# A change to a kernel

A Trainium2 kernel in raw Bass. Each change is traced through the code before it is run; then its result is given, and at the end why.

## The inputs

From the reference program:

~~~python
kernel_name = 'mk_recurrent_d1_jaxref_r4_57a778'
~~~

The reference program's inputs, by name, type and shape:

~~~text
L0_attn_x: float32 [16, 512, 256]
L0_attn_ln0_w: float32 [256]
L0_attn_ln0_b: float32 [256]
L0_attn_ln1_w: float32 [256]
L0_attn_ln1_b: float32 [256]
L0_attn_ln2_w: float32 [256]
L0_attn_ln2_b: float32 [256]
L0_attn_time_decay: float32 [256]
L0_attn_time_first: float32 [256]
L0_attn_tmk: float32 [256]
L0_attn_tmv: float32 [256]
L0_attn_tmr: float32 [256]
L0_attn_Wk: float32 [256, 256]
L0_attn_Wv: float32 [256, 256]
L0_attn_Wr: float32 [256, 256]
L0_attn_Wo: float32 [256, 256]
L0_attn_cmk: float32 [256]
L0_attn_cmr: float32 [256]
L0_attn_Wfk: float32 [1024, 256]
L0_attn_Wfr: float32 [256, 256]
L0_attn_Wfv: float32 [256, 1024]
L0_ffn_Wg: float32 [256, 8]
L0_ffn_W1: float32 [8, 256, 512]
L0_ffn_W2: float32 [8, 512, 256]
~~~

## The kernel

This version passes the check below. Parts that the changes do not touch are left out, as marked.

~~~python
import math
from contextlib import ExitStack
import concourse.bass as bass
from concourse import mybir
F32 = mybir.dt.float32
I32 = mybir.dt.int32
F32R = mybir.dt.float32r
ALU = mybir.AluOpType
ACT = mybir.ActivationFunctionType
AX_X = mybir.AxisListType.X
ds = bass.ds
P = 128
ROUTER_ROUNDS = 3
# ... lines 14 to 20 left out
PARAMS = ["ln1_w", "ln1_b", "ln2_w", "ln2_b", "decay", "first", "tmk", "tmv", "tmr", "cmk", "cmr"]
class Steps:
    def __init__(self, eng, sem, per_run, run, waited):
        self.eng, self.sem, self.per_run, self.run, self.waited = eng, sem, per_run, run, waited
        self.k = 0
    def then(self, ins):
        ins.then_inc(self.sem, 1)
        self.k += 1
        return self.k
    def wait(self, k=None):
        self.eng.wait_ge(self.sem, self.run * self.per_run + (self.k if k is None else k))
        if not isinstance(self.run, int):
            self.eng.sem_inc(self.waited)
    def end(self):
        assert self.k == self.per_run, (self.k, self.per_run)
def rwkv_times_moe(nc, x, xT, vec, ln0_w, ln0_b, WkT, WvT, WrT, WoT, WfkT, WfrT, WfvT, Wg, W1, W2,
                   consts, tile_iota, token_ids, pad_rows, sorted_list, xs_rows, out):
    T, C = x.shape
    SEQ = 512
    NB = T // SEQ
    CH = C // P
    J = SEQ // P
    NTILE = T // P
    HID = WfkT.shape[1]
    HC = HID // P
    E, _, F = W1.shape
# ... lines 47 to 54 left out
    assert NB == 4 * (ROUTER_ROUNDS + 1) and BIT_ROUND == ROUTER_ROUNDS + 1 and NTILE % LT == 0
    with ExitStack() as ctx:
# ... lines 57 to 67 left out
        wk, wv, wr, wo = (planned(n, [P, CH, C]) for n in ("wk", "wv", "wr", "wo"))
        mix_hi, mix_lo = (planned(n, [P, CH, SEQ], F32R) for n in ("mix_hi", "mix_lo"))
        wfk_hi, wfk_lo = (planned(n, [P, CH, HID], F32R) for n in ("wfk_hi", "wfk_lo"))
# ... lines 71 to 76 left out
        vecs = sb("vecs", [P, CH, len(PARAMS)])
        V = {n: i for i, n in enumerate(PARAMS)}
        wneg = sb("wneg", [P, CH])
# ... lines 80 to 93 left out
        bnst0 = sb("bnst0", [P, J, 6])
        mv0 = sb("mv0", [P, J, 2])
# ... lines 96 to 124 left out
        x_in = part(J * C).rearrange("p (j c) -> p j c", j=J)
# ... lines 126 to 129 left out
        wfr = part(CH * C).rearrange("p (k n) -> p k n", k=CH)
        wfk = kf2.rearrange("p h t -> p (h t)")[:, 0:CH * HID].rearrange("p (k n) -> p k n", k=CH)
        wfv = part(HC * C).rearrange("p (k n) -> p k n", k=HC)
        xa = [desk[:, i * 1024:(i + 1) * 1024].rearrange("p (j c) -> p j c", j=J) for i in range(2)]
        xta = [desk[:, 2048 + i * 1024:3072 + i * 1024].rearrange("p (k t) -> p k t", k=CH) for i in range(2)]
# ... lines 135 to 141 left out
        logits, probs, work, pexp, selT, oneT, win, mask8 = (routing() for _ in range(8))
        small = routing(8 * NTILE)
        mvA = routing(2 * NTILE)
# ... lines 145 to 177 left out
        s_idx = sb("s_idx", [P, RING], I32)
        gate_of = [list_sb[:, t, 1:2].bitcast(F32) for t in range(NT)]
        norm_of = [list_sb[:, t, 2:4].bitcast(F32) for t in range(NT)]
        psT = ctx.enter_context(nc.psum_tensor("psT", [P, 2, 512], F32))
# ... lines 182 to 188 stand in the diff
        x_in x_out s_out fetched x0_ready scaled0 embedded moments_step ln1_stats cf1_ready hn1_ready tr1_done
        h1_ready mix1_step mix1_done mixr1_done proj_done kvr_ready wkv_step pre_done relu2_done exp_done att_done o_done
        state_done log_done gap_done past_done now_done
        x2_done ln2_step ln2_stats cf2_ready hn2_ready tr2_done h2_ready mix2_step mixk_done mixk_hi wfk_hi_done mix2_done mixr2_done
# ... lines 193 to 196 left out
        S = {n: sem(n) for n in names}
        def tile_row(b):
            return s_ring[:, ds((b & 3) * (J * C), J * C)]
        def wait_run(eng, s, value):
            eng.wait_ge(s, value)
            if not isinstance(value, int):
                eng.sem_inc(S["waited"])
# ... lines 204 to 206 left out
        y_ps = [psM[:, 2, 0:C], psR[:, 0:C], psKV[:, 0, 0:C], psKV[:, 1, 0:C]]
# ... lines 208 to 212 left out
        def _(sp):
            def load_tokens(n):
                if n >= 2:
                    sp.wait_ge(S["a_stats"], n - 1)
                sp.dma_start(xa[n % 2], xrows[:, n * J:(n + 1) * J, :]).then_inc(S[f"xa_in{n % 2}"], 16)
            def load_channels(n):
                if n >= 2:
                    sp.wait_ge(S["logits_done"], n - 1)
                sp.dma_start(xta[n % 2], xT_k[:, :, n * SEQ:(n + 1) * SEQ]).then_inc(S[f"xta_in{n % 2}"], 16)
            def load_weights(ready, *pairs):
                for w_sb, w_dram in pairs:
                    sp.dma_start(w_sb, w_dram.rearrange("(k p) n -> p k n", p=P)).then_inc(S[ready], 16)
            def load_x(b):
                sp.dma_start(x_in, xrows[:, ds(b * J, J), :]).then_inc(S["x_in"], 16)
            def copy_x(b):
                sp.dma_start(xs_store[:, ds(b * J, J), 0:C], xrows[:, ds(b * J, J), :]).then_inc(S["x_out"], 16)
            def x_free(b):
                wait_run(sp, S["embedded"], b)
            def store_s(b):
# ... lines 232 to 271 stand in the diff
                wait_run(sp, S["s_out"], (b - 3) * 16)
                load_x(b)
                store_s(b - 3)
                copy_x(b - 5)
            sp.wait_ge(S["routed"], 1)
            for e in range(E):
                sp.dma_start(w2_sb.rearrange("p (e k f) -> p e k f", e=E, k=FK)[:, e],
                             W2[e].rearrange("(k p) f -> p k f", p=P)).then_inc(S["w2_in"], 16)
            store_s(NB - 3)
            for b in range(NB - 5, NB):
                copy_x(b)
            sp.wait_ge(S["list_scattered"], 16 * NTILE)
            sp.dma_start(list_sb[:].rearrange("p n w -> p (n w)"),
                         sorted_list.rearrange("(p n) w -> p (n w)", p=P)).then_inc(S["list_in"], 16)
            sp.wait_ge(S["att_done"], CH * NB)
            for e in range(E):
                sp.dma_start(w1_sb.rearrange("p (e k f) -> p e k f", e=E, k=CH)[:, e],
                             W1[e].rearrange("(k p) f -> p k f", p=P)).then_inc(S["w1_in"], 16)
            store_s(NB - 2)
            store_s(NB - 1)
        @block.gpsimd
        def _(pool):
            pool.memset(minus_half[:], -0.5).then_inc(S["pool_const"], 1)
            pool.wait_ge(S["pool_const"], 1)
            mv = mvA.rearrange("p (n s) -> p n s", s=2)
            sv = small.rearrange("p (k n) -> p k n", n=NTILE)
            def norm_scales(g, first, last):
                st = Steps(pool, S["pow_ready"], 8, g, S["waited"])
                n = slice(first * J, (last + 1) * J)
                mean, var, half = mv[:, n, 0], mv[:, n, 1], minus_half[:, n]
                scale0, offset0, r, offset = stats0[:, n, 0], stats0[:, n, 1], info[:, n, 2], info[:, n, 3]
                pool.wait_ge(S["a_step"], 2 * last + 2)
                st.then(pool.tensor_scalar(sv[:, 0, n], var, EPS, 1.0, ALU.add, ALU.mult))
                st.wait()
                st.then(pool.tensor_tensor(r, sv[:, 0, n], half, ALU.pow))
                st.wait()
                pool.tensor_tensor(sv[:, 1, n], var, r, ALU.mult)
                st.then(pool.tensor_scalar(sv[:, 2, n], mean, -1.0, 0.0, ALU.mult, ALU.add))
                st.wait()
                st.then(pool.tensor_tensor(sv[:, 3, n], sv[:, 1, n], r, ALU.mult))
                st.wait()
                st.then(pool.tensor_scalar(sv[:, 4, n], sv[:, 3, n], EPS, 1.0, ALU.add, ALU.mult))
                st.wait()
                st.then(pool.tensor_tensor(sv[:, 5, n], sv[:, 4, n], half, ALU.pow))
                st.wait()
                st.then(pool.tensor_tensor(scale0, sv[:, 5, n], r, ALU.mult))
                st.wait()
                pool.tensor_tensor(offset0, sv[:, 2, n], scale0, ALU.mult)
                st.then(pool.tensor_tensor(offset, sv[:, 2, n], r, ALU.mult))
                st.end()
            def add_to_list(b, half):
                wait_run(pool, S["list_cur"], b - (LIST_ROUND - 1))
                if isinstance(b, int) and b == LIST_ROUND:
# ... lines 325 to 328 left out
            def rstd(b, stats, mv, lnw, cf, step, ready):
                st = Steps(pool, S[step], 2, b, S["waited"])
# ... lines 331 to 338 left out
            def rstd1(b):
                rstd(b, "ln1_stats", mv1, lnw1, cf1, "rstd1_step", "cf1_ready")
            def rstd2(b):
                rstd(b, "ln2_stats", mv2, lnw2, cf2, "rstd2_step", "cf2_ready")
# ... lines 343 to 347 left out
            def round_(b, listing=False, ahead=True):
                if ahead:
                    rstd1(b + 1)
                if listing:
                    add_to_list(b, 0)
                if not ahead:
                    add_to_list(b, 1)
                rstd2(b)
                if not ahead:
                    zero_rows()
                if listing and ahead:
                    add_to_list(b, 1)
# ... lines 360 to 368 stand in the diff
            with pool.Fori(LIST_ROUND + 1, NB - 1) as b:
                round_(b, listing=True)
            round_(NB - 1, listing=True, ahead=False)
            def gather(t, i, columns=slice(0, 2 * C), source=xs_rows[:, :]):
# ... lines 373 to 391 left out
            pool.wait_ge(S["s_out"], 16 * NB)
# ... lines 393 to 395 left out
                scatter(t, t % RING)
                if t + RING < TILES:
                    gather(t + RING, t % RING)
            for i in range(RING):
# ... lines 400 to 407 stand in the diff
                for j in range(J):
                    ins = act.activation(x_in[:, j], x_in[:, j], ACT.Identity,
                                         scale=stats_cur[:, j, 0:1], bias=stats_cur[:, j, 1:2])
                ins.then_inc(S["x0_ready"], 1)
# ... lines 412 to 418 left out
            def affine(b, tr_done, w, bias, ready):
                wait_run(act, S[tr_done], b + 1)
                for c in range(CH):
                    act.activation(hT[:, c, 1:SEQ + 1], psT[:, c, :], ACT.Identity,
                                   scale=vecs[:, c, V[w]:V[w] + 1], bias=vecs[:, c, V[bias]:V[bias] + 1]
                                   ).then_inc(S[ready], 1)
            def norm1(b):
                if not (isinstance(b, int) and b < 2):
                    wait_run(act, S["tr2_done"], b - 1)
                norm(b, cf1, "cf1_ready", "hn1_ready")
            def affine1(b):
                if not (isinstance(b, int) and b < 2):
                    wait_run(act, S["mixr2_done"], b - 1)
                affine(b, "tr1_done", "ln1_w", "ln1_b", "h1_ready")
            def norm2(b):
                if not (isinstance(b, int) and b == NB - 1):
                    wait_run(act, S["tr1_done"], b + 2)
                norm(b, cf2, "cf2_ready", "hn2_ready")
            def affine2(b):
                if not (isinstance(b, int) and b == NB - 1):
# ... lines 439 to 441 left out
            def take_kvr(b, lo, hi):
                if lo == 0 and not (isinstance(b, int) and b == 0):
                    wait_run(act, S["att_done"], 2 * b)
                for u in range(lo, hi):
                    act.wait_ge(S["proj_done"], b * (3 * CH) + (u + 1))
                    dst, src = kvs[:, u // CH, u % CH, :], psM[:, u % 3, :]
                    if u // CH == 2:
                        act.activation(dst, src, ACT.Tanh, scale=0.5).then_inc(S["kvr_ready"], 1)
                    else:
                        act.activation(dst, src, ACT.Copy).then_inc(S["kvr_ready"], 1)
            def exponents(b):
                for c in range(CH):
                    wait_run(act, S["pre_done"], b * CH + (c + 1))
                    act.activation(E2[:, c], qb[c], ACT.Relu, bias=wneg[:, c:c + 1]).then_inc(S["relu2_done"], 1)
            def exp_past(b):
                wait_run(act, S["pre_done"], b * CH + CH)
                act.activation(E1, E1, ACT.Exp).then_inc(S["exp_done"], 1)
# ... lines 459 to 464 stand in the diff
                    act.activation(lb[c][:, 1:SEQ + 1], lb[c][:, 1:SEQ + 1], ACT.Ln).then_inc(S["log_done"], 1)
            def shares(b):
                for c in range(CH):
                    wait_run(act, S["gap_done"], b * CH + (c + 1))
# ... lines 469 to 473 left out
            def split_mix(b, c):
                wait_run(act, S["mixk_done"], CH * b + (c + 1))
                act.activation(mix_hi[:, c], kx[:, c], ACT.Copy).then_inc(S["mixk_hi"], 1)
# ... lines 477 to 484 left out
            def sigmoid_fr(b):
                if not (isinstance(b, int) and b == 0):
# ... lines 487 to 492 left out
                for h in chunks:
                    relu(b, h)
            def squares(b, *chunks):
                for h in chunks:
# ... lines 497 to 502 stand in the diff
                        squares(b - 1, h)
                    relus(b - 1, 2)
                shares(b)
                if ffn:
                    relus(b - 1, 3, 4)
                    squares(b - 1, 2)
                    relus(b - 1, 5)
                if ahead:
                    norm1(b + 1)
                if ffn:
                    relus(b - 1, 6)
                    squares(b - 1, 3)
                    relus(b - 1, 7)
                    squares(b - 1, 4, 5, 6, 7)
                if softmax:
                    act.wait_ge(S["route_exp_in"], 1)
                    act.activation(probs, logits, ACT.Exp).then_inc(S["route_exp_out"], 1)
                if ahead:
# ... lines 521 to 528 stand in the diff
                    if further:
                        norm0(b + 2)
                affine2(b)
                if ahead:
                    exp_past(b + 1)
                    take_kvr(b + 1, 4, 5)
                    exponents(b + 1)
                split_mix(b, 0)
                split_mix(b, 1)
                if ahead:
# ... lines 539 to 548 stand in the diff
            exp_past(0)
            exponents(0)
# ... lines 551 to 557 stand in the diff
                round_(b)
            round_(NB - 2, further=False)
            round_(NB - 1, ahead=False)
            relus(NB - 1, 0, 1)
            for h in range(2, HC):
# ... lines 563 to 566 left out
            def xn(t, i, g):
                act.wait_ge(S[f"gathered{i}"], g * 16 + 16)
                if not (isinstance(t, int) and t < 2):
# ... lines 570 to 572 left out
            def take_xn(t, i):
                wait_run(act, S["turned"], t + 1)
                if not (isinstance(t, int) and t < 2):
                    wait_run(act, S["h_done"], t - 1)
                act.activation(xnT[t % 2].rearrange("p k t -> p (k t)"), psT[:, t % 2, 0:C], ACT.Copy
                               ).then_inc(S["xn_taken"], 1)
            def split_w2(e):
                n = slice(e * CH * F, (e + 1) * CH * F)
                act.activation(w2_hi[:, n], w2_sb[:, n], ACT.Copy).then_inc(S["w2_hi_done"], 1)
# ... lines 582 to 617 left out
        @block.tensor
        def _(pe):
            def router_weights():
                pe.wait_ge(S["wg_in"], 16)
                for k in range(CH):
# ... lines 623 to 639 stand in the diff
            def softmax(b, point):
                if point == 1:
                    pe.wait_ge(S["route_step"], R_PEXP)
                    for j in range(J):
                        ins = pe.transpose(psR[:, j * P:(j + 1) * P], pexp[:, j * P:(j + 1) * P], ident)
                    ins.then_inc(S["probs_turned"], 1)
                elif point >= 2:
                    sum_bit(b, point)
            def route(b, point):
                pe.wait_ge(S["route_step"], (R_COUNTS, R_SEL, R_ONEHOT, R_KEPT)[point])
                if point == 0:
                    pe.matmul(psR[:, 0:1], esum, tiny[:, 5:6], start=True, stop=True)
                    ins = pe.matmul(psR[:, 1:2], eprefix, tiny[:, 6:7], start=True, stop=True)
                elif point == 1:
                    for j in range(J):
                        ins = pe.transpose(psR[:, j * P:(j + 1) * P], oneT[:, j * P:(j + 1) * P], ident)
                elif point == 2:
                    ins = pe.matmul(psR[:], prefix, pexp, start=True, stop=True)
                else:
                    ins = pe.matmul(psR[:], ones, pexp, start=True, stop=True)
                ins.then_inc(S["route_pe"], 1)
            nothing = lambda b, point: None
# ... lines 662 to 667 left out
            def turn1(b):
                if not (isinstance(b, int) and b < 2):
                    wait_run(pe, S["h2_ready"], CH * b - CH)
                turn(b, "hn1_ready", "tr1_done")
            def turn2(b):
                wait_run(pe, S["h1_ready"], CH * b + 2 * CH) if not (isinstance(b, int) and b == NB - 1) else None
                turn(b, "hn2_ready", "tr2_done")
            def project(b, *ms):
                for m in ms:
# ... lines 677 to 681 left out
                    for c in range(CH):
# ... lines 683 to 685 left out
                        elif not (isinstance(b, int) and b == 0):
                            if u == 0:
                                wait_run(pe, S["kvr_ready"], b * (3 * CH))
                                if not (isinstance(b, int) and b == 1):
                                    wait_run(pe, S["sigf_done"], 2 * b - 2)
                            else:
                                wait_run(pe, S["x2_done"], b)
                        for k in range(CH):
                            ins = pe.matmul(psM[:, u % 3, :], w[:, k, c * P:(c + 1) * P], mixA[:, m, k, :],
                                            start=(k == 0), stop=(k == CH - 1))
# ... lines 696 to 702 stand in the diff
                    for c in range(CH):
                        ins = pe.matmul(psM[:, 1 + j // 2, (j % 2) * C:(j % 2 + 1) * C],
                                        att[:, c, j * P:(j + 1) * P], wo[:, c, :], start=(c == 0), stop=(c == CH - 1))
                ins.then_inc(S["o_done"], 1)
            def hidden(b, extra, rnd):
                wait_run(pe, S["mixk_hi"], CH * b + CH)
                for h in range(HC):
                    if h < 3:
                        if isinstance(b, int) and b == NB - 1:
# ... lines 712 to 718 left out
                    for k in range(CH):
                        pe.matmul(psM[:, h % 3, :], wfk_hi[:, k, n], mix_hi[:, k, :],
# ... lines 721 to 725 left out
                    for k in range(CH):
                        ins = pe.matmul(psM[:, h % 3, :], wfk_hi[:, k, n], mix_lo[:, k, :],
                                        start=False, stop=(k == CH - 1))
                    ins.then_inc(S["kf_done"], 1)
                    if h == 4:
                        extra(rnd, 0)
            def receptance(b):
                wait_run(pe, S["mixr2_done"], b + 1)
                for u in range(2):
                    pe.wait_ge(S["relu_done"], b * HC + (HC + u - 2))
                    for j in (2 * u, 2 * u + 1):
                        for k in range(CH):
                            ins = pe.matmul(psM[:, (HC + u) % 3, (j % 2) * C:(j % 2 + 1) * C],
                                            mixB_r[:, k, j * P:(j + 1) * P], wfr[:, k, :],
                                            start=(k == 0), stop=(k == CH - 1))
                    ins.then_inc(S["fr_done"], 1)
            def channel_out(b, j):
                if j == 0:
                    pe.wait_ge(S["sq_done"], b * HC + HC)
                    if not (isinstance(b, int) and b == 0):
                        wait_run(pe, S["s_mult"], b)
                for h in range(HC):
                    ins = pe.matmul(psKV[:, j // 2, (j % 2) * C:(j % 2 + 1) * C], kf2[:, h, j * P:(j + 1) * P],
                                    wfv[:, h, :], start=(h == 0), stop=(h == HC - 1))
                ins.then_inc(S["kv_done"], 1)
            def round_(b, extra, ffn=True, ahead=True):
                if ffn:
                    hidden(b - 1, extra, b)
                    receptance(b - 1)
                else:
                    extra(b, 0)
                if ahead:
                    turn1(b + 1)
                if ffn and ahead:
                    channel_out(b - 1, 0)
                project_out(b)
                if ffn and not ahead:
                    channel_out(b - 1, 0)
                extra(b, 1)
                if ahead:
                    project(b + 1, 0, 1)
                if ffn:
                    channel_out(b - 1, 1)
                turn2(b)
                extra(b, 2)
                if ahead:
                    project(b + 1, 2)
                if ffn:
                    channel_out(b - 1, 2)
                extra(b, 3)
                if ffn:
# ... lines 777 to 792 stand in the diff
                round_(b, sum_bit)
            round_(SELECT_ROUND, route)
            with pe.Fori(LIST_ROUND, NB - 1) as b:
                round_(b, nothing)
            round_(NB - 1, nothing, ahead=False)
# ... lines 798 to 801 left out
            def turn_x(t, i):
                wait_run(pe, S["xn_done"], t + 1)
                if not (isinstance(t, int) and t < 2):
# ... lines 805 to 808 left out
            def mlp_in(t, i):
                wait_run(pe, S["w1_taken"], t + 1)
                wait_run(pe, S["xn_taken"], t + 1)
                if not (isinstance(t, int) and t < 2):
# ... lines 813 to 820 left out
            def mlp_out(t, i):
                src = expert_at[0:1, t:t + 1] if isinstance(t, int) else expert_at[0:1, ds(t, 1)]
                w = pe.value_load(src, min_val=0, max_val=(E - 1) * FK * C)
# ... lines 824 to 830 left out
                for f in range(FK):
                    n = slice(f * P, (f + 1) * P)
                    pe.matmul(y_ps[t % 4], hT_hi[t % 3][:, n], w2_of(w2_hi, f)[:, ds(w, C)], start=(f == 0), stop=False)
                    pe.matmul(y_ps[t % 4], hT_hi[t % 3][:, n], w2_of(w2_lo, f)[:, ds(w, C)], start=False, stop=False)
                    ins = pe.matmul(y_ps[t % 4], hT_lo[t % 3][:, n], w2_of(w2_hi, f)[:, ds(w, C)],
# ... lines 836 to 855 left out
        def _(v):
# ... lines 857 to 861 left out
            ins.then_inc(S["columns_set"], 1)
            v.wait_ge(S["columns_set"], 1)
            def decay_parts():
                v.wait_ge(S["decay_exp"], 1)
# ... lines 866 to 906 stand in the diff
            over_e = lambda a: a.rearrange("p (t o) -> p t o", o=1).to_broadcast([P, NTILE, E])
            sm = lambda k: small[:, k * NTILE:(k + 1) * NTILE]
# ... lines 909 to 915 stand in the diff
                R.wait()
                R.then(v.memset(et(reset)[:, :, 0], 0.0))
                v.wait_ge(S["pow_ready"], 8 * (ROUTER_ROUNDS + 2))
                R.then(v.tensor_tensor(te(logits), te(logits), info[:, :, 2:3].to_broadcast([P, NTILE, E]), ALU.mult))
                R.wait()
                R.then(v.tensor_reduce(sm(6), te(logits), AX_X, ALU.max))
                R.wait()
                v.tensor_tensor(te(logits), te(logits), over_e(sm(6)), ALU.subtract).then_inc(S["route_exp_in"], 1)
# ... lines 924 to 933 left out
                assert R.k == R_PEXP, R.k
            def turned_probabilities():
                v.wait_ge(S["probs_turned"], 1)
                R.then(v.tensor_copy(selT, psR[:]))
# ... lines 938 to 943 stand in the diff
                if isinstance(b, int) and b == ROUTER_ROUNDS and point == 2:
                    st.then(v.memset(t_f, 0.0))
                    st.then(v.memset(bit.bitcast(I32), 1 << 29))
                else:
                    wait_run(v, S["bit_summed"], (b - BIT_ROUND) * 4 + bits)
                    v.tensor_scalar(bit.bitcast(I32), bit.bitcast(I32), 1, None, ALU.logical_shift_right)
                    st.then(v.scalar_tensor_tensor(kept, psR[:, 0:1], float(CAP), cand, ALU.is_ge, ALU.mult))
                    st.wait()
                    st.then(v.tensor_tensor(t_f, t_f, kept, ALU.max))
                st.wait()
                st.then(v.tensor_tensor(cand.bitcast(I32), t_f.bitcast(I32), bit.bitcast(I32), ALU.bitwise_or))
                st.wait()
                v.tensor_scalar(work, selT, cand, None, ALU.is_ge, ALU.add, accum_out=cnt).then_inc(S["bit_counted"], 1)
# ... lines 957 to 967 stand in the diff
            def count_ties():
                v.wait_ge(S["bit_summed"], 30)
                v.wait_ge(S["bit_counted"], 30)
                R.then(v.scalar_tensor_tensor(kept, psR[:, 0:1], float(CAP), cand, ALU.is_ge, ALU.mult))
# ... lines 972 to 979 left out
            def select():
                v.wait_ge(S["route_pe"], 1)
                R.then(v.tensor_scalar(tiny[:, 7:8], psR[:, 0:1], -1.0, float(CAP), ALU.mult, ALU.add))
                R.wait()
                R.then(v.tensor_tensor(tiny[:, 8:9], tiny[:, 7:8], psR[:, 1:2], ALU.subtract))
# ... lines 985 to 989 left out
            def choose():
                v.wait_ge(S["route_pe"], 2)
                R.then(v.tensor_copy(work.rearrange("p (t j e) -> p j t e", j=J, e=E),
                                     psR[:].rearrange("p (j t e) -> p j t e", j=J, e=E)))
# ... lines 994 to 1016 left out
            def keep_prefix():
                v.wait_ge(S["route_pe"], 3)
                R.then(v.tensor_copy(win, psR[:]))
                assert R.k == R_KEPT, R.k
            def place_tokens():
                v.wait_ge(S["route_pe"], 4)
                R.then(v.tensor_copy(et(logits), psR[:].rearrange("p (t e) -> p e t", e=E)))
                R.wait()
                R.then(v.tensor_tensor_scan(work, reset, logits, 0.0, ALU.mult, ALU.add))
# ... lines 1026 to 1038 left out
                R.then(v.tensor_tensor(work, work, logits, ALU.subtract))
# ... lines 1040 to 1069 left out
            def list_part(b):
                n = b - LIST_ROUND
                if not (isinstance(b, int) and b == LIST_ROUND):
                    wait_run(v, S["list_scattered"], n * (16 * LT))
                v.tensor_copy(place_cur[:], place[:, ds(n * LT, LT)])
                v.tensor_copy(info_cur[:].rearrange("p t w -> p (t w)"),
                              info[:].rearrange("p t w -> p (t w)")[:, ds(n * (4 * LT), 4 * LT)].bitcast(I32)
                              ).then_inc(S["list_cur"], 1)
            def listing(b, point):
                if point == 0:
                    list_part(b)
            def fetch(b):
                if not (isinstance(b, int) and b == 0):
                    wait_run(v, S["x0_ready"], b)
                v.tensor_copy(stats_cur[:].rearrange("p j s -> p (j s)"),
                              stats0[:].rearrange("p t s -> p (t s)")[:, ds(b * (2 * J), 2 * J)]
                              ).then_inc(S["fetched"], 1)
            def moments(b, mv, st, ready):
                xs = tile_row(b)
                for j in range(J):
                    ins = v.bn_stats(bnst[:, j], xs[:, j * C:(j + 1) * C])
# ... lines 1091 to 1095 left out
            def moments1(b):
                st = Steps(v, S["moments_step"], 1, b, S["waited"])
# ... lines 1098 to 1104 left out
            def mix(c, dst, m):
                return v.scalar_tensor_tensor(dst[:, c], dmix[:, c], vecs[:, c, V[m]:V[m] + 1],
                                              hT[:, c, 0:SEQ], ALU.mult, ALU.add)
            def mix1(b):
                if not (isinstance(b, int) and b < 2):
                    wait_run(v, S["mix2_done"], b - 1)
                st = Steps(v, S["mix1_step"], CH, b, S["waited"])
# ... lines 1112 to 1124 left out
            def mix2(b):
                st = Steps(v, S["mix2_step"], CH, b, S["waited"])
# ... lines 1127 to 1138 left out
            def wkv_start(b):
                st = Steps(v, S["wkv_step"], WKV_STEPS, b, S["waited"])
                for c in range(CH):
                    v.wait_ge(S["kvr_ready"], b * (3 * CH) + (c + 1))
                    st.then(v.tensor_tensor_scan(pp[c][:, 1:SEQ + 1], wneg[:, c:c + 1].to_broadcast([P, SEQ]),
# ... lines 1144 to 1147 left out
                for c in range(CH):
                    st.wait(3 + c)
                    v.tensor_scalar(E1[:, c], qb[c], wneg[:, c:c + 1], 0.0, ALU.add, ALU.min).then_inc(S["pre_done"], 1)
# ... lines 1151 to 1155 left out
            def wkv_gap(b):
                for c in range(CH):
                    wait_run(v, S["log_done"], b * CH + (c + 1))
                    v.tensor_tensor(qb[c], qb[c], lb[c][:, 0:SEQ], ALU.add).then_inc(S["gap_done"], 1)
            def wkv_mix(b):
                st = Steps(v, S["wkv_step"], WKV_STEPS, b, S["waited"])
# ... lines 1162 to 1192 left out
                if not (isinstance(b, int) and b == 0):
# ... lines 1194 to 1196 left out
                    v.scalar_tensor_tensor(att[:, c], r[:, c], 1.0, E2[:, c], ALU.add, ALU.mult
                                           ).then_inc(S["att_done"], 1)
                st.end()
            def wkv(b, extra, ahead, further):
# ... lines 1201 to 1209 stand in the diff
                    moments1(b + 1)
                if not (isinstance(b, int) and b < 2):
                    residual2(b - 2)
                else:
                    extra(b, 1)
                wkv_mix(b)
                if not (isinstance(b, int) and b < 2):
                    extra(b, 1)
                if ahead and further:
                    fetch(b + 2)
            def residual1(b):
                st = Steps(v, S["ln2_step"], 1, b, S["waited"])
# ... lines 1222 to 1237 left out
            def embed_scale(b):
                wait_run(v, S["x0_ready"], b + 1)
                if isinstance(b, int) and b == 0:
                    v.wait_ge(S["params_in"], 48)
                v.tensor_tensor(x_in, x_in, over_j(w0_bc), ALU.mult).then_inc(S["scaled0"], 1)
            def embed_shift(b):
                wait_run(v, S["scaled0"], b + 1)
                v.tensor_tensor(tile_row(b).rearrange("p (j c) -> p j c", j=J), x_in, over_j(b0_bc), ALU.add
# ... lines 1246 to 1250 left out
            def round_(b, extra, ffn=True, ahead=True, further=True):
                wkv(b, extra, ahead, further)
                if ahead:
                    mix1(b + 1)
                residual1(b)
                extra(b, 2)
                if ahead:
                    mix1_r(b + 1)
                    wkv_start(b + 1)
                else:
# ... lines 1261 to 1283 stand in the diff
                    v.wait_ge(S["pow_ready"], 24)
                round_(b, router_point)
            round_(ROUTER_ROUNDS, softmax)
            with v.Fori(BIT_ROUND, SELECT_ROUND) as b:
                round_(b, try_bit)
            round_(SELECT_ROUND, route)
            round_(LIST_ROUND, route)
            with v.Fori(LIST_ROUND + 1, NB - 2) as b:
                round_(b, listing)
            round_(NB - 2, listing, further=False)
            round_(NB - 1, listing, ahead=False, further=False)
            gate_out(NB - 2)
            residual2(NB - 2)
            def mlp_input(t, i):
                src = expert_at[0:1, t:t + 1] if isinstance(t, int) else expert_at[0:1, ds(t, 1)]
                w = v.value_load(src, min_val=0, max_val=(E - 1) * CH * F)
                if not (isinstance(t, int) and t < 2):
                    wait_run(v, S["h_done"], t - 1)
                v.tensor_copy(w1_t[t % 2].rearrange("p k f -> p (k f)"), w1_sb[:, ds(w, CH * F)]
# ... lines 1303 to 1317 left out
            def combine(t, i, g):
                st = Steps(v, S["combine_step"], 2, t, S["waited"])
                th = th_t[t % 4]
                wait_run(v, S["tanh_done"], t + 1)
                if isinstance(t, int) and t < RING:
# ... lines 1323 to 1330 left out
            def step(t, i, g):
                if not (isinstance(t, int) and t < RING):
# ... lines 1333 to 1349 left out
def kernel(**inputs):
# ... lines 1351 to 1355 left out
    T, C = x.shape
    E = a["L0_ffn_Wg"].shape[1]
    names = dict(ln1_w="ln1_w", ln1_b="ln1_b", ln2_w="ln2_w", ln2_b="ln2_b", decay="time_decay",
# ... lines 1359 to 1389 left out
~~~

## The check

Each version is built for the chip and then run in the instruction-level simulator with its race detector on. The run must end, and the outputs must be finite and agree with the reference within bounds. A version can fail by a data race, a semaphore race, a deadlock, NaN or inf, wrong values, a read of memory that it has not written, or a refusal by the build. The simulator fills memory that was never written with NaN and refuses most reads of bytes that still belong to an earlier tile.

## Change 1, to the kernel above

~~~diff
--- before.py
+++ after.py
@@ -182,7 +182,7 @@
         psM = ctx.enter_context(nc.psum_tensor("psM", [P, 3, 512], F32))
         psKV = ctx.enter_context(nc.psum_tensor("psKV", [P, 2, 512], F32))
         psR = ctx.enter_context(nc.psum_tensor("psR", [P, 512], F32))
-        names = """waited params_in ident_in consts_in xa_in0 xa_in1 xta_in0 xta_in1 weights_in proj_w_in wg_in halved
+        names = """waited params_in ident_in consts_in wo_in xa_in0 xa_in1 xta_in0 xta_in1 weights_in proj_w_in wg_in halved
         a_step a_stats logits_done logits_kept wg_mean wg_ready decay_exp pool_const columns_set
         var_ready pow_ready bit_step bit_counted bit_summed route_step route_pe route_exp_in route_exp_out
         probs_turned routed pads_out list_cur list_scattered list_in w1_in w2_in w2_hi_done w2_first_done w2_split
@@ -232,40 +232,55 @@
                 wait_run(sp, S["s_done"], b + 1)
                 sp.dma_start(xs_store[:, ds(b * J, J), C:2 * C],
                              tile_row(b).rearrange("p (j c) -> p j c", j=J)).then_inc(S["s_out"], 16)
-            load_tokens(0)
             sp.dma_start(x_in, xrows[:, 0:J, :]).then_inc(S["x_in"], 16)
-            load_tokens(1)
             sp.dma_start(cst[:], consts[:, 0:5 * P].rearrange("p (i q) -> p i q", i=5)).then_inc(S["ident_in"], 16)
             sp.dma_start(wg_sb.rearrange("p (k e) -> p k e", k=CH),
                          Wg.rearrange("(k p) e -> p k e", p=P)).then_inc(S["wg_in"], 16)
             sp.dma_start(vecs[:], vec.rearrange("(c p) n -> p c n", p=P)).then_inc(S["params_in"], 16)
             sp.dma_start(w0_bc[:], ln0_w.partition_broadcast(P)).then_inc(S["params_in"], 16)
             sp.dma_start(b0_bc[:], ln0_b.partition_broadcast(P)).then_inc(S["params_in"], 16)
+            load_tokens(1)
             load_channels(0)
+            load_tokens(2)
             load_channels(1)
             load_weights("proj_w_in", (wk[:], WkT), (wv[:], WvT), (wr[:], WrT))
-            for n in (2, 3):
-                load_tokens(n)
-                load_channels(n)
-            load_weights("weights_in", (wo[:], WoT), (wfv, WfvT), (wfk, WfkT), (wfr, WfrT))
+            load_tokens(3)
+            x_free(1)
+            load_x(1)
+            load_weights("wo_in", (wo[:], WoT))
+            load_channels(2)
+            load_tokens(4)
+            load_channels(3)
+            load_channels(4)
+            load_weights("weights_in", (wfv, WfvT), (wfk, WfkT), (wfr, WfrT))
+            load_tokens(5)
             sp.dma_start(erev, consts[:, 5 * P:5 * P + E]).then_inc(S["consts_in"], 16)
             sp.dma_start(iota_sb[0:1, :], tile_iota).then_inc(S["consts_in"], 16)
             sp.dma_start(ids_sb, token_ids).then_inc(S["consts_in"], 16)
+            for n in (5, 6, 7):
+                load_channels(n)
+            x_free(2)
+            load_x(2)
+            load_tokens(6)
             sp.dma_start(sorted_list, pad_rows).then_inc(S["pads_out"], 16)
-            x_free(1)
-            load_x(1)
-            for n in (4, 5):
+            for n in (8, 9, 10):
+                load_channels(n)
+            load_tokens(7)
+            load_channels(11)
+            load_channels(12)
+            x_free(3)
+            load_x(3)
+            for n in (8, 9, 10):
                 load_tokens(n)
-                load_channels(n)
-            for b in range(ROUTER_ROUNDS):
-                if b + 2 == 4:
-                    store_s(0)
-                    sp.wait_ge(S["s_out"], 16)
-                x_free(b + 2)
-                load_x(b + 2)
-                for n in range(4 * b + 6, min(4 * b + 10, NB)):
-                    load_tokens(n)
-                    load_channels(n)
+                load_channels(n + 5)
+            load_tokens(11)
+            load_tokens(12)
+            store_s(0)
+            sp.wait_ge(S["s_out"], 16)
+            x_free(4)
+            load_x(4)
+            for n in (13, 14, 15):
+                load_tokens(n)
             store_s(1)
             with sp.Fori(5, NB) as b:
                 x_free(b)
@@ -360,9 +375,12 @@
             norm_scales(0, 0, 0)
             rstd1(0)
             norm_scales(1, 1, 3)
-            for b in range(ROUTER_ROUNDS):
-                round_(b)
-                norm_scales(b + 2, 4 * b + 4, 4 * b + 7)
+            round_(0)
+            for b in range(1, ROUTER_ROUNDS):
+                rstd1(b + 1)
+                norm_scales(b + 1, 4 * b, 4 * b + 3)
+                rstd2(b)
+            norm_scales(ROUTER_ROUNDS + 1, NB - 4, NB - 1)
             with pool.Fori(ROUTER_ROUNDS, LIST_ROUND) as b:
                 round_(b)
             round_(LIST_ROUND, listing=True)
@@ -400,8 +418,6 @@
                 pool.wait_ge(S[f"rows_out{i}"], 16 * len(range(i, TILES, RING)))
         @block.scalar
         def _(act):
-            act.wait_ge(S["params_in"], 48)
-            act.activation(wneg[:], vecs[:, :, V["decay"]], ACT.Exp).then_inc(S["decay_exp"], 1)
             def norm0(b):
                 wait_run(act, S["fetched"], b + 1)
                 wait_run(act, S["x_in"], 16 * b + 16)
@@ -459,6 +475,10 @@
             def exp_now(b):
                 wait_run(act, S["relu2_done"], b * CH + CH)
                 act.activation(E2, E2, ACT.Exp, scale=-1.0).then_inc(S["exp_done"], 1)
+            def keep_logits(k):
+                act.wait_ge(S["logits_done"], 4 * k + 4)
+                act.activation(logits[:, k * 4 * J * E:(k + 1) * 4 * J * E], psR[:, 0:4 * J * E], ACT.Copy
+                               ).then_inc(S["logits_kept"], 1)
             def logs(b):
                 for c in range(CH):
                     wait_run(act, S["state_done"], b * CH + (c + 1))
@@ -497,6 +517,8 @@
                     square(b, h)
             def round_(b, ffn=True, ahead=True, softmax=False, further=True):
                 logs(b)
+                if not ffn:
+                    keep_logits(0)
                 if ffn:
                     for h in range(2):
                         relus(b - 1, h)
@@ -521,8 +543,13 @@
                     affine1(b + 1)
                 if ffn:
                     sigmoid_fr(b - 1)
+                else:
+                    act.wait_ge(S["weights_in"], 16 * 3)
+                    act.activation(wfk_hi[:], wfk, ACT.Copy).then_inc(S["wfk_hi_done"], 1)
                 if ahead:
                     take_kvr(b + 1, 0, 2)
+                if isinstance(b, int) and b < 2:
+                    keep_logits(b + 1)
                 norm2(b)
                 if ahead:
                     take_kvr(b + 1, 2, 4)
@@ -539,10 +566,10 @@
                     exp_now(b + 1)
                     take_kvr(b + 1, 5, 6)
             norm0(0)
+            act.wait_ge(S["params_in"], 48)
+            act.activation(wneg[:], vecs[:, :, V["decay"]], ACT.Exp).then_inc(S["decay_exp"], 1)
             norm1(0)
             affine1(0)
-            act.wait_ge(S["weights_in"], 16 * 4)
-            act.activation(wfk_hi[:], wfk, ACT.Copy).then_inc(S["wfk_hi_done"], 1)
             take_kvr(0, 0, 2)
             norm0(1)
             take_kvr(0, 2, 4)
@@ -551,7 +578,7 @@
             exp_now(0)
             take_kvr(0, 4, 6)
             round_(0, ffn=False)
-            with act.Fori(1, ROUTER_ROUNDS) as b:
+            for b in range(1, ROUTER_ROUNDS):
                 round_(b)
             round_(ROUTER_ROUNDS, softmax=True)
             with act.Fori(BIT_ROUND, NB - 2) as b:
@@ -623,17 +650,20 @@
                     ins = pe.matmul(psR[:, 0:E], ones, wg_sb[:, k * E:(k + 1) * E], start=(k == 0), stop=(k == CH - 1))
                 ins.then_inc(S["wg_mean"], 1)
                 pe.wait_ge(S["wg_ready"], 1)
-            def router(n, q, g):
-                pe.wait_ge(S[f"xta_in{q % 2}"], g * 16 + 16)
-                if not (isinstance(n, int) and n < 4):
-                    wait_run(pe, S["logits_kept"], n - 3)
+            def router(n):
+                q = n % 4
+                pe.wait_ge(S[f"xta_in{n % 2}"], n // 2 * 16 + 16)
+                if n >= 4:
+                    pe.wait_ge(S["logits_kept"], n // 4)
                 for j in range(J):
                     for k in range(CH):
-                        ins = pe.matmul(psR[:, (q * J + j) * E:(q * J + j + 1) * E], xta[q % 2][:, k, j * P:(j + 1) * P],
+                        ins = pe.matmul(psR[:, (q * J + j) * E:(q * J + j + 1) * E], xta[n % 2][:, k, j * P:(j + 1) * P],
                                         wgc[:, k * E:(k + 1) * E], start=(k == 0), stop=(k == CH - 1))
                 ins.then_inc(S["logits_done"], 1)
+            ROUTERS = ((6,), (7,), (8,), (9, 10)), ((11,), (12,), (13,), ()), ((14,), (15,), (), ())
             def router_point(b, point):
-                router(b * 4 + (4 + point), point, b * 2 + (2 + point // 2))
+                for n in ROUTERS[b][point]:
+                    router(n)
             def sum_bit(b, point):
                 pe.wait_ge(S["bit_counted"], (b - BIT_ROUND) * 4 + (point + 3))
                 pe.matmul(psR[:, 0:1], esum, tiny[:, 4:5], start=True, stop=True).then_inc(S["bit_summed"], 1)
@@ -696,7 +726,9 @@
                         ins.then_inc(S["proj_done"], 1)
             def project_out(b):
                 wait_run(pe, S["att_done"], CH * b + CH)
-                if not (isinstance(b, int) and b == 0):
+                if isinstance(b, int) and b == 0:
+                    pe.wait_ge(S["halved"], 1)
+                else:
                     wait_run(pe, S["relu_done"], HC * b)
                     wait_run(pe, S["sigf_done"], 2 * b - 1)
                 for j in range(J):
@@ -777,16 +809,17 @@
                     channel_out(b - 1, 3)
             pe.wait_ge(S["ident_in"], 16)
             router_weights()
-            router(0, 0, 0)
-            router(1, 1, 0)
+            router(0)
+            router(1)
             turn1(0)
-            router(2, 2, 1)
-            router(3, 3, 1)
+            router(2)
             pe.wait_ge(S["proj_w_in"], 48)
             project(0, 0, 1, 2)
-            pe.wait_ge(S["halved"], 1)
+            for n in range(3, 6):
+                router(n)
             round_(0, router_point, ffn=False)
-            with pe.Fori(1, ROUTER_ROUNDS) as b:
+            pe.wait_ge(S["halved"], 2)
+            for b in range(1, ROUTER_ROUNDS):
                 round_(b, router_point)
             round_(ROUTER_ROUNDS, softmax)
             with pe.Fori(BIT_ROUND, SELECT_ROUND) as b:
@@ -866,41 +899,46 @@
                 v.tensor_scalar(half_w[:], wneg[:], 0.5, None, ALU.mult)
                 v.tensor_scalar(wneg[:], wneg[:], -1.0, None, ALU.mult)
                 v.tensor_scalar(half_u[:], vecs[:, :, V["first"]], 0.5, None, ALU.mult)
+            def halve_wo():
+                v.wait_ge(S["wo_in"], 16)
+                v.tensor_scalar(wo[:].rearrange("p k n -> p (k n)"), wo[:].rearrange("p k n -> p (k n)"), 0.125, None,
+                                ALU.mult).then_inc(S["halved"], 1)
             def prepare():
-                v.wait_ge(S["weights_in"], 16 * 4)
-                v.tensor_scalar(wo[:].rearrange("p k n -> p (k n)"), wo[:].rearrange("p k n -> p (k n)"), 0.125, None, ALU.mult)
+                v.wait_ge(S["weights_in"], 16 * 3)
                 v.tensor_scalar(wfv.rearrange("p k n -> p (k n)"), wfv.rearrange("p k n -> p (k n)"), 0.5, None,
                                 ALU.mult)
                 v.wait_ge(S["wfk_hi_done"], 1)
                 v.tensor_tensor(wfk_lo[:], wfk, wfk_hi[:].bitcast(F32), ALU.subtract).then_inc(S["halved"], 1)
-                v.wait_ge(S["halved"], 1)
             def router_weights():
                 v.wait_ge(S["wg_mean"], 1)
                 for k in range(CH):
                     ins = v.scalar_tensor_tensor(wgc[:, k * E:(k + 1) * E], psR[:, 0:E], -1.0 / C,
                                                  wg_sb[:, k * E:(k + 1) * E], ALU.mult, ALU.add)
                 ins.then_inc(S["wg_ready"], 1)
-            def statistics(b, i, g):
-                st = Steps(v, S["a_step"], 2, b, S["waited"])
-                wait_run(v, S[f"xa_in{i}"], g * 16 + 16)
+            def statistics(n):
+                st = Steps(v, S["a_step"], 2, n, S["waited"])
+                if n == 0:
+                    v.wait_ge(S["x_in"], 16)
+                else:
+                    v.wait_ge(S[f"xa_in{n % 2}"], (n + 1) // 2 * 16)
+                src = x_in if n == 0 else xa[n % 2]
                 for j in range(J):
-                    ins = v.bn_stats(bnst0[:, j], xa[i][:, j])
+                    ins = v.bn_stats(bnst0[:, j], src[:, j])
                 ins.then_inc(S["a_stats"], 1)
-                wait_run(v, S["a_stats"], b + 1)
+                v.wait_ge(S["a_stats"], n + 1)
                 for j in range(J):
                     ins = v.bn_aggr(mv0[:, j], bnst0[:, j])
                 st.then(ins)
                 st.wait()
-                st.then(v.tensor_copy(mvA[:, ds(b * (2 * J), 2 * J)], mv0[:].rearrange("p j s -> p (j s)")))
+                st.then(v.tensor_copy(mvA[:, n * (2 * J):(n + 1) * (2 * J)], mv0[:].rearrange("p j s -> p (j s)")))
                 st.wait()
                 st.end()
-            def keep_logits(n, q):
-                wait_run(v, S["logits_done"], n + 4)
-                v.tensor_copy(logits[:, ds(n * (J * E), J * E)], psR[:, q * J * E:(q + 1) * J * E]
-                              ).then_inc(S["logits_kept"], 1)
+            STATISTICS = ((), (), (5,), (), ()), ((6,), (7,), (8,), (9,), (10,)), ((11,), (12,), (13, 14), (15,), ())
             def router_point(b, point):
-                statistics(b * 4 + (4 + point), point % 2, b * 2 + (2 + point // 2))
-                keep_logits(b * 4 + point, point)
+                if b == 0 and point == 3:
+                    prepare()
+                for n in STATISTICS[b][point]:
+                    statistics(n)
             R = Steps(v, S["route_step"], R_ALL, 0, S["waited"])
             te = lambda a: a.rearrange("p (t e) -> p t e", e=E)
             et = lambda a: a.rearrange("p (e t) -> p e t", e=E)
@@ -909,7 +947,7 @@
             def scores():
                 v.wait_ge(S["logits_done"], NB)
                 R.then(v.tensor_copy(logits[:, (NB - 4) * J * E:NB * J * E], psR[:, 0:4 * J * E]))
-                v.wait_ge(S["logits_kept"], NB - 4)
+                v.wait_ge(S["logits_kept"], NB // 4 - 1)
                 v.wait_ge(S["consts_in"], 48)
                 v.tensor_copy(info[:, :, 0:1].rearrange("p t o -> p (t o)").bitcast(I32), ids_sb)
                 R.then(v.memset(reset, 1.0))
@@ -938,6 +976,8 @@
                 R.wait()
             t_f, bit, cand, kept, cnt = (tiny[:, k:k + 1] for k in range(5))
             def try_bit(b, point):
+                if point == 4:
+                    return
                 bits = 2 + point
                 st = Steps(v, S["bit_step"], 3 * 4, b - BIT_ROUND, S["waited"])
                 st.k = 3 * bits
@@ -957,11 +997,12 @@
             def softmax(b, point):
                 if point < 3:
                     (scores, probabilities, turned_probabilities)[point]()
-                if point >= 2:
+                if 2 <= point < 4:
                     try_bit(b, point)
             def route(b, point):
                 if b == SELECT_ROUND:
-                    (count_ties, select, choose, keep_prefix)[point]()
+                    if point < 4:
+                        (count_ties, select, choose, keep_prefix)[point]()
                 elif point == 0:
                     place_tokens()
                     list_part(b)
@@ -1201,9 +1242,12 @@
                 wkv_state(b)
                 if ahead:
                     embed_scale(b + 1)
+                    if isinstance(b, int) and b == 0:
+                        wkv_gap(b)
                     embed_shift(b + 1)
                 extra(b, 0)
-                wkv_gap(b)
+                if not (isinstance(b, int) and b == 0):
+                    wkv_gap(b)
                 if not (isinstance(b, int) and b < 2):
                     gate_out(b - 2)
                 if ahead:
@@ -1261,23 +1305,25 @@
                     first_indices()
                 extra(b, 3)
                 mix2(b)
-            statistics(0, 0, 0)
+                extra(b, 4)
+            statistics(0)
             router_weights()
+            statistics(1)
             v.wait_ge(S["pow_ready"], 8)
             fetch(0)
-            statistics(1, 1, 0)
             embed_scale(0)
             embed_shift(0)
             moments1(0)
-            statistics(2, 0, 1)
-            statistics(3, 1, 1)
+            statistics(2)
+            statistics(3)
             decay_parts()
             mix1(0)
             mix1_r(0)
             v.wait_ge(S["pow_ready"], 16)
             fetch(1)
             wkv_start(0)
-            prepare()
+            halve_wo()
+            statistics(4)
             round_(0, router_point, ffn=False)
             for b in range(1, ROUTER_ROUNDS):
                 if b == 2:
~~~

### Trace

**Step 1. Hunks in order.**
- Names: semaphore `wo_in` is added.
- SP: loads are reordered. `load_tokens(0)` is gone; `wo` moves from `weights_in` to `wo_in`; `xa`, `xta` and `x_in` loads interleave.
- Pool: `norm_scales` moves between `rstd1` and `rstd2`.
- Act: the `wneg` Exp moves after `norm0(0)`. New `keep_logits(k)` copies psR into `logits` and increments `logits_kept`. `wfk_hi` moves into round 0. The `Fori(1, ROUTER_ROUNDS)` becomes a Python loop.
- PE: `router(n)` waits `logits_kept >= n // 4`; a `ROUTERS` table places routers 6 to 15; the `halved` waits are split.
- DVE: `halve_wo`, a shorter `prepare`, `statistics(n)` with a `STATISTICS` table; `keep_logits` is removed; `scores` waits `NB // 4 - 1`; there is an extra point 4; `wkv_gap(0)` moves.

**Step 2. Token slots.** Does `(n + 1) // 2 * 16` match the loads? Slot 1 receives n=1, 3, 5, giving 16, 32, 48; the formula gives 16, 32, 48. Slot 0 now starts at n=2: n=2, 4, 6 give 16, 32, 48, and the formula agrees. Reuse: `load_tokens(4)` waits `a_stats >= 3`, which `statistics(2)`, the previous reader of `xa[0]`, supplies. The last, n=15, waits for 14, supplied by `statistics(13)`, the previous reader of slot 1. `statistics(0)` reads `x_in` after `x_in >= 16`. `norm0(0)` overwrites it only after `fetched`, which follows `pow_ready >= 8`, itself after `a_step >= 2`. The slots agree.

**Step 3. Channel slots.** `router(n)` waits `n // 2 * 16 + 16` on `xta_in{n % 2}`: n=0 gives 16, n=7 gives 64, the fourth odd load. `load_channels(n)` waits `logits_done >= n - 1`, so router n-2 has finished with the slot. Counts are consistent.

**Step 4. Weights.** `halve_wo` waits `wo_in >= 16` and raises `halved` to 1, which `project_out(0)` awaits. `prepare` waits `weights_in` 48 (three DMAs, the full total) and `wfk_hi_done`, and raises `halved` to 2. PE waits `halved >= 2` before round 1, so `hidden(0)` and `channel_out(0)` see finished `wfk_lo` and `wfv`. Squares overwrite `kf2`, the home of `wfk`, only after `kf_done` from those matmuls. Closed by `pe.wait_ge(S["halved"], 2)`.

**Step 5. Pool.** Groups run g=0, 1, then 2 (tiles 4 to 7), 3 (8 to 11), 4 (12 to 15), in order, so `g * 8` counts hold. Group 2 needs `a_step >= 16`, reached by `statistics(7)` at round 1 point 1. That needs `load_tokens(7)`, behind `load_channels(10)` with `logits_done >= 9`, i.e. router 8 in PE round 0. No cycle arises there.

**Step 6. Routers through round 0.** `keep_logits` is now on Act, and each call releases four routers: `logits_kept` = 1 frees 4 to 7, 2 frees 8 to 11, 3 frees 12 to 15. PE runs 0, 1, 2, `project(0, 0, 1, 2)`, 3, then 4. Router 4 waits `logits_kept >= 1`. Act gives that after `logs(0)`, whose `state_done` comes from DVE `wkv_state(0)`; its inputs were projected already. Passes.

PE round 0 is: router 6, `turn1(1)`, `project_out(0)`, router 7, `project(1, 0, 1)`, `turn2(0)`, router 8. Act round 0 reaches `take_kvr(1, 0, 2)`, then `keep_logits(1)`, which waits `logits_done >= 8`. Router 7 supplies the eighth, and `project(1, 0, 1)` supplies the `proj_done` that `take_kvr` needs. Both precede router 8, which waits `logits_kept >= 2`. Round 0 gets through; routers 9 and 10 use the same release.

**Step 7. Routers in round 1.** Does the same order hold with the round 1 row `((11,), (12,), (13,), ())`? Point 0, inside `hidden(0, extra, 1)` at `h == 4`, is router 11: 11 // 4 = 2, satisfied. Point 1 is router 12, and `pe.wait_ge(S["logits_kept"], n // 4)` asks for 3.

The third increment is `keep_logits(2)`, issued in Act `round_(1)` by `if isinstance(b, int) and b < 2: keep_logits(b + 1)`. On Act's queue it stands after `take_kvr(b + 1, 0, 2)`, i.e. `take_kvr(2, 0, 2)`. That one waits
`act.wait_ge(S["proj_done"], b * (3 * CH) + (u + 1))`
with b=2, u=0: `6 * CH + 1`. Projections for runs 0 and 1 give exactly `6 * CH`.

The next increment comes from `project(2, ...)`. In PE's round the order is `extra(b, 1)`, then `if ahead: project(b + 1, 0, 1)`. PE therefore sits in router 12's wait, before `project(2, 0, 1)`.

**Step 8. Can anything break the cycle?** The wait for `logits_done >= 12` is not the obstacle; router 11 satisfies it. Could another engine raise `logits_kept`? The DVE `keep_logits` is deleted, and the printed increment is only in Act's. The calls are `keep_logits(0)` under `not ffn` and `keep_logits(b + 1)` for b = 0 and 1; none earlier gives 3. Could `proj_done` come from elsewhere? The printed increment sits at the end of `project`; `hidden` uses `kf_done`, `project_out` uses `o_done`, `receptance` uses `fr_done`. Some lines of `project` are left out, but PE does not reach its call. Each queue executes its waits in program order, so neither engine can skip ahead.

Is it reached? Router 12 follows `project_out(1)`, which needs `att_done` from DVE `wkv_mix(1)`. That comes after `statistics(7)`, available by step 5. Even if something stopped earlier, it would also be a hang.

**Step 9. Remaining places.** Round 2 routers 14 and 15 would use the same release 3. `scores` waits `NB // 4 - 1` = 3 for NB = 16, matching three `keep_logits` calls. The copy of psR columns 0 to `4*J*E` happens with four routers complete and the next four held, so no bank conflict shows. `try_bit` and `route` ignore point 4, so `extra(b, 4)` is harmless there.

**Step 10. Weighing.** The slot counts, weights and Pool groups hold. The certain fault on every schedule is the round 1 cycle: PE waits for `logits_kept` 3 ahead of `project(2, 0, 1)`, while Act waits for that projection ahead of `keep_logits(2)`. The forecast is a deadlock.

Verdict before the run: it deadlocks (chance of passing: 4 in 100).

### Result

The version deadlocked.

~~~text
DeadlockException: Deadlock detected!
simulate(): machine quiescent with 64 timeline(s) still parked — deadlock:
  core 0 I-133: parked on SemWait { wait: SyncWait { sync_type: semaphore, id: 115, ant_name: Some("logits_done"), wait_mode: sem_ge_imm, wait_value: Some(13), wait_reg: None }, receive_overhead_ns: 0 }
  core 0 I-1381: parked on SemWait { wait: SyncWait { sync_type: semaphore, id: 158, ant_name: Some("proj_done"), wait_mode: sem_ge_imm, wait_value: Some(13), wait_reg: None }, receive_overhead_ns: 8 }
  core 0 I-3285: parked on SemWait { wait: SyncWait { sync_type: semaphore, id: 116, ant_name: Some("logits_kept"), wait_mode: sem_ge_imm, wait_value: Some(3), wait_reg: None }, receive_overhead_ns: 29 }
[cut]
~~~

## Trying a fix

Step 7 found this cycle: PE's `logits_kept` 3 is router 12's wait, and Act's `proj_done` 13 is `6 * CH + 1`. SP's `logits_done` 13 is `load_channels(14)`, a victim. Router 12 must follow `project(2, 0, 1)`; point 2 mirrors router 8.

~~~diff
--- before.py
+++ after.py
@@ -661,5 +661,5 @@
                                         wgc[:, k * E:(k + 1) * E], start=(k == 0), stop=(k == CH - 1))
                 ins.then_inc(S["logits_done"], 1)
-            ROUTERS = ((6,), (7,), (8,), (9, 10)), ((11,), (12,), (13,), ()), ((14,), (15,), (), ())
+            ROUTERS = ((6,), (7,), (8,), (9, 10)), ((11,), (), (12, 13), ()), ((14,), (15,), (), ())
             def router_point(b, point):
                 for n in ROUTERS[b][point]:
~~~

`project(2, 0, 1)` now precedes router 12, so Act passes `take_kvr(2, 0, 2)`, and `keep_logits(2)` needs only router 11. Routers keep their order and counts. SP's `load_channels(14)` moves later, but `statistics(10)` at point 4 needs router 12, which depends on nothing after `residual1(1)`. A hidden fault in round 2 or later, or in left-out lines, remains the main risk. Chance of passing: 85 in 100.

The patched version passed the check.

The pass confirms that the cycle is gone. The patch cures it and keeps the rest of the change, giving up router 12's place ahead of `project(2, 0, 1)`. "must follow" holds only while `keep_logits(2)` stands behind `take_kvr(2, 0, 2)`. "depends on nothing after `residual1(1)`" is too broad: it is meant of DVE's queue, but on the other queues `turn2(1)` comes first and needs Pool's `rstd2(1)` and Act's `norm2(1)`, which follow `residual1(1)`. The patched version was not run on a chip.

## Why change 1 failed

The rule comes from the code and is confirmed by the message: a wait must not precede, on its queue, the work that its setter needs.

Before the change DVE copied the logits at each router point. That copy waited only for the router just before the one it released, and at points 0 to 2 it stood ahead of `wkv_start(b + 1)`, so no projection of the next run stood between.

A chip would hang too: both waits are real semaphore waits in in-order streams, and the Trainium skill's hang-debugging page lists unsatisfiable waits as a cause (chip not run).

The trace in hindsight. Step 7 decided it, and its order of PE and Act in round 1 holds. The message also settles step 8's question whether round 1 is reached, and step 6's claim that round 0 gets through. The patched version's pass bears out step 9's release counts.

Step 4's "only after `kf_done` from those matmuls" rests on left-out lines of `square` and `relu`. Step 8's "the printed increment sits at the end of `project`" leans on a body partly left out, and its "Even if something stopped earlier" was a hedge the run made needless. No second fault was named, and none showed.

To carry over. When an instruction that frees a buffer moves to another engine's queue, list for each release the waits standing before it there, and check that none needs work the waiting engine issues only after that release. Do this for every round, since here round 0 was safe and round 1 was not.
